# A change to a kernel

A Trainium2 kernel in raw Bass. Each change is traced through the code before it is run; then its result is given, and at the end why.

## The inputs

From the reference program:

~~~python
kernel_name = 'mk_adaln_ffn_d2_seqx_r4_91ae7b'
~~~

The reference program's inputs, by name, type and shape:

~~~text
x: float32 [32, 64, 1024]
cond_128: float32 [32, 128]
fside_S_0: float32 [64]
L0_cond_weight: float32 [64, 16, 9]
L0_cond_c_weight: float32 [64, 128]
L0_ffn_W: float32 [1024, 1024]
L0_ffn_b: float32 [1024]
L0_ffn_A: float32 [64, 1024]
L0_ffn_B: float32 [1024, 64]
L0_ffn_gate_w: float32 [4, 1024]
L0_ffn_gate_b: float32 [4]
L1_cond_W0: float32 [128, 128]
L1_cond_b0: float32 [128]
L1_cond_W1: float32 [128, 128]
L1_cond_b1: float32 [128]
L1_cond_W2: float32 [128, 8]
L1_cond_b2: float32 [8]
L1_cond_weight: float32 [8, 64, 64, 1]
L1_cond_bias_k: float32 [8, 64]
L1_ffn_W_base: float32 [1024, 1024]
L1_ffn_b_base: float32 [1024]
L1_ffn_W_router: float32 [8, 1024]
L1_ffn_b_router: float32 [8]
L1_ffn_lora_A: float32 [8, 1024, 16]
L1_ffn_lora_B: float32 [8, 16, 1024]
~~~

## The kernel

This version passes the check below. Parts that the changes do not touch are left out, as marked.

~~~python
from contextlib import ExitStack
import numpy as np
import concourse.bass as bass
from concourse import mybir
F32 = mybir.dt.float32
F32R = mybir.dt.float32r
ALU = mybir.AluOpType
ACT = mybir.ActivationFunctionType
AX_X = mybir.AxisListType.X
P = 128
NB, CH, D = 32, 64, 1024
TILES = NB * CH // P
PAIRS = TILES // 2
NCH = D // P
HK = NCH // 2
BANK = 512
GROUPS, TAPS, PAD = 4, 9, 4
GC = CH // GROUPS
POS = P // GC
QB = D // POS
QX = QB + 1
TOEP = 2 * POS + POS - 1
RANK = 64
RANKS = (8, 16, 32, 64)
HID0 = RANK + len(RANKS)
BIAS_HI, BIAS_LO = 64, 96
ROWS0 = BIAS_LO + 1
EXP, ER = 8, 16
HID1 = EXP * ER + EXP
W0COLS, W1COLS = D + HID0, D + HID1
FULL = 2
HALF = (432, 464)
PLAIN = (W0COLS - 2 * HALF[0], W1COLS - 2 * HALF[1])
REST = (D - 2 * HALF[0], D - 2 * HALF[1])
HMAX, PMAX = max(HALF), max(PLAIN)
# ... lines 36 to 39 left out
SLOTS = 7
P1, P2, P3, P4, P5, P6, P7 = range(7)
SUMS_AT = (T1, T3, T4, T2)
T_AT = {i: SUMS_AT.index(i) for i in SUMS_AT}
KMIX = 8
OQ = P // (2 * KMIX)
MIXES = CH // OQ
EMB = 128
WARM = 7
# ... lines 49 to 52 left out
PACK = PK_B0 + 2
RW_FS = 0
RW_GB = RW_FS + CH
RW_B2 = RW_GB + len(RANKS)
RW_RB = RW_B2 + KMIX
ROW = RW_RB + EXP
FR_C = ROW
FR_CW = FR_C + NB
FR_TAPS = FR_CW + CH
FRONT = FR_TAPS + GROUPS * 2 * P
AGG_PAIR, PREP_FIRST, PREP_LAST = 2, 3, 6
def layer(g):
    return g // PAIRS
def build(nc, x, xblk, front, wcat0, bcat0, bias0, wcat1, bcat1, b_base, pack, mixw, bias_k, out):
    x_t = x.rearrange("(t n) c h -> t (n c) h", n=2)
    out_t = out.rearrange("(t n) c h -> t (n c) h", n=2)
    def scratch(name, shape):
        return nc.dram_tensor(name, shape, F32, kind="Internal").ap()
# ... lines 71 to 75 left out
    with ExitStack() as ctx:
        def sb(name, shape, dt=F32):
            return ctx.enter_context(nc.sbuf_tensor(name, shape, dt))
        def bank(name):
            return ctx.enter_context(nc.psum_tensor(name, [P, BANK], F32))
        def sem(name):
            return ctx.enter_context(nc.semaphore(name))
        with (nc.sbuf_tensor("wb_raw", [P, SLOTS, HK, HMAX], F32) as wb_raw,
              nc.sbuf_tensor("wp_place", [P, NCH, 2, PMAX], F32) as wp_place,
              nc.sbuf_tensor("lb_place", [P, 2, D], F32) as lb_place):
# ... lines 86 to 91 left out
        with nc.sbuf_tensor("wb_rows", [P, SLOTS, HK, HMAX], F32) as wb_rows:
# ... lines 93 to 132 left out
        with nc.sbuf_tensor("w_raw", [P, NCH, W0COLS], F32) as w_raw:
# ... lines 134 to 136 left out
        with nc.sbuf_tensor("praw", [P, 4, HMAX], F32) as praw:
            pass
        prep_lo = sb("prep_lo", [P, 4, HMAX], F32R)
        with nc.sbuf_tensor("kernels_sb", [P, TILES * P], F32) as kernels_sb:
# ... lines 141 to 152 left out
        blk_loaded = [sem("blk_loaded0"), sem("blk_loaded1")]
        x_loaded = [sem(f"x_loaded{q}") for q in range(4)]
        x_stored = [sem(f"x_stored{q}") for q in range(4)]
        slot_loaded = [sem(f"slot_loaded{i}") for i in range(SLOTS)]
        wp_loaded, lb_loaded = sem("wp_loaded"), sem("lb_loaded")
        ctx_stored, aggb_stored, agg_stored = sem("ctx_stored"), sem("aggb_stored"), sem("agg_stored")
        prep_raw, prep_stored = sem("prep_raw"), sem("prep_stored")
        whi_done, wlo_done = sem("whi_done"), sem("wlo_done")
        t_sum = sem("t_sum")
        thi_done = {i: sem(f"thi_done{i}") for i in SUMS_AT}
        tlo_done = {i: sem(f"tlo_done{i}") for i in SUMS_AT}
        lbhi_done, lblo_done, bias_split = sem("lbhi_done"), sem("lblo_done"), sem("bias_split")
        ahi_done = [sem(f"ahi_done{i}") for i in range(4)]
        alo_done = [sem(f"alo_done{i}") for i in range(4)]
        s_sum = sem("s_sum")
        shi_done = [sem(f"shi_done{i}") for i in range(4)]
        slo_done = [sem(f"slo_done{i}") for i in range(4)]
        uthi_done, uthi_second, utlo_done = sem("uthi_done"), sem("uthi_second"), sem("utlo_done")
        prep_sum, phi_done, plo_done = sem("prep_sum"), sem("phi_done"), sem("plo_done")
        slot_hi = [sem(f"slot_hi{i}") for i in range(SLOTS)]
        slot_lo = [sem(f"slot_lo{i}") for i in range(SLOTS)]
        plain_hi, plain_lo = sem("plain_hi"), sem("plain_lo")
        rank_hi, rank_lo = sem("rank_hi"), sem("rank_lo")
        mix_done, sum_done = sem("mix_done"), sem("sum_done")
        dense0_done, b12_read = sem("dense0_done"), sem("b12_read")
        pl_done = sem("pl_done")
        p_done = [sem(f"p{i + 1}_done") for i in range(7)]
        c11_done, c12_done, c21_done, c22_done = sem("c11_done"), sem("c12_done"), sem("c21_done"), sem("c22_done")
        took_p1, took_p5, took_u2, took_w = sem("took_p1"), sem("took_p5"), sem("took_u2"), sem("took_w")
        fin11, fin12, fin21, fin22 = sem("fin11"), sem("fin12"), sem("fin21"), sem("fin22")
        finq = [sem("finq0"), sem("finq1")]
        x_biased = [sem(f"x_biased{q}") for q in range(4)]
        gate_op, gate_max, exp_done = sem("gate_op"), sem("gate_max"), sem("exp_done")
        gated, ut_done = sem("gated"), sem("ut_done")
        rest_half, hid_done = sem("rest_half"), sem("hid_done")
        consts = sem("consts")
        first_sum, first_hi, first_lo = sem("first_sum"), sem("first_hi"), sem("first_lo")
        ctx_terms, ctx_mm, ctx_sum = sem("ctx_terms"), sem("ctx_mm"), sem("ctx_sum")
        mlp_mm, mlp_h = sem("mlp_mm"), sem("mlp_h")
        att_op, att_exp, att_t, att_copied = sem("att_op"), sem("att_exp"), sem("att_t"), sem("att_copied")
        att_diag_done = sem("att_diag_done")
        agg_mm, agg_zero, agg_read = sem("agg_mm"), sem("agg_zero"), sem("agg_read")
        aggb_mm, aggb_copied = sem("aggb_mm"), sem("aggb_copied")
        block = ctx.enter_context(nc.Block())
        LAST = 2 * PAIRS - 1
        GATE0, GATE1 = 7, 6
        N_CONSTS = 9 + EXP
        CONVS = 2 * TILES
        def hi(part):
            return part.bitcast(F32)
        def region(q):
            return q // 2, *((0, BANK) if q % 2 == 0 else (BANK, D))
        def slot_b(part, i, l):
            return part[:, i, :, 0:HALF[l]]
        def slot_weights(i, l):
            if l == 1 and i == T2:
                return prep_hi[:, :, :], prep_lo[:, :, :]
            return slot_b(wb_hi, i, l), slot_b(wb_lo, i, l)
        def rows(q, g, a, b):
            if g == PAIRS - 1 and q % 2 == 1:
                at = FR_TAPS + BANK * (q // 2) + a - BANK
                return first_in[:, at:at + b - a]
            return (xs_turn if g == PAIRS else xs)[q // 2][:, a:b]
        def raw_block(kc, i):
            h = HALF[0]
            return w_raw[:, kc + HK * (i // 2), h * (i % 2):h * (i % 2) + h]
        def prep_block(i):
            return praw[:, i, :]
        def slot_part(part, i, n):
            return part[:, i, HK // 2 * n:HK // 2 * (n + 1), 0:HALF[1]]
        def plain_part(part, n):
            return part[:, HK * n:HK * (n + 1), 0:PLAIN[1]]
        def rank_part(part, n):
            return part[:, D // 2 * n:D // 2 * (n + 1)]
        def wide(s):
            return b_p[s][:, 0:2 * PMAX].rearrange("p (v c) -> p v c", v=2)
        def made(g):
            return g - FULL + 1
        def a_free(eng, op, g):
            if 1 <= g <= FULL:
                eng.wait_ge(dense0_done, 2 * g - 1 + op // 2)
            elif g > FULL:
                if op == A11:
                    eng.wait_ge(p_done[P1], made(g - 1))
                if op == A12:
                    eng.wait_ge(p_done[P2], made(g - 1))
                if op == A21:
                    eng.wait_ge(pl_done, 2 * g)
                if op == A22:
                    eng.wait_ge(p_done[P4], made(g - 1))
        S_ORDER = (S1, S3, S2, S4)
        @block.sync
        def _(sp):
            def load_blocks(T):
                if T < TILES:
                    sp.dma_start(blk[T % 2][:, :], xblk[T]).then_inc(blk_loaded[T % 2], 16)
                elif T < 2 * TILES:
                    sp.dma_start(blk[T % 2][:, 0:D], x1_t[T - TILES]).then_inc(blk_loaded[T % 2], 16)
            def load_rows(g):
                if g <= LAST:
                    l = layer(g)
                    src = (ctx_d, aggb_d)[l].rearrange("(g n) c -> g (n c)", n=4)[g - PAIRS * l]
                    sp.dma_start(ctx_row[:, :, :].rearrange("p t c -> p (t c)"),
                                 src.partition_broadcast(P)).then_inc(ctx_loaded, 16)
            def load_agg(g):
                if PAIRS <= g <= LAST:
                    t = 2 * (g - PAIRS)
                    sp.dma_start(agg[:, :, :], agg_d[t:t + 2].rearrange("t p c -> p t c")).then_inc(agg_loaded, 16)
            def load_w(k):
                sp.dma_start(w_raw[:, k, :], wcat0[:, k, :]).then_inc(w_loaded[k], 16)
            def load_x(q, g):
                l = layer(g)
                s, a, b = region(q)
                sp.dma_start(rows(q, g, a, b), (x_t, x1_t)[l][2 * (g - PAIRS * l) + s][:, a:b]).then_inc(x_loaded[q], 16)
            def store_x(q, g):
                l = layer(g)
                s, a, b = region(q)
                sp.dma_start((x1_t, out_t)[l][2 * (g - PAIRS * l) + s][:, a:b], rows(q, g, a, b)).then_inc(x_stored[q], 16)
            def stored(q, g):
                sp.wait_ge(x_stored[q], 16 * (g + 1))
            half = FR_TAPS + GROUPS * P
            sp.dma_start(first_in[:, FR_TAPS:half], front[:, FR_TAPS:half]).then_inc(s_taps[0], 16)
            sp.dma_start(first_in[:, half:], front[:, half:]).then_inc(s_taps[1], 16)
            sp.dma_start(first_in[:, 0:FR_TAPS], front[:, 0:FR_TAPS]).then_inc(s_front, 16)
            sp.dma_start(blk[0][:, GROUPS * QX:], xblk[0][:, GROUPS * QX:]).then_inc(blk_loaded[0], 16)
            sp.dma_start(blk[1][:, 0:GROUPS * QX], xblk[1][:, 0:GROUPS * QX]).then_inc(s_sample[1], 16)
            for k in range(4):
                load_w(k)
            sp.dma_start(blk[1][:, GROUPS * QX:], xblk[1][:, GROUPS * QX:]).then_inc(blk_loaded[1], 16)
            for k in range(4, NCH):
                load_w(k)
            sp.dma_start(pk[:, :], pack).then_inc(s_mlp, 16)
            sp.dma_start(bias_raw[BIAS_HI:ROWS0, :], bias0).then_inc(s_bias0, 16)
            sp.dma_start(xs[1][:, :], bcat0).then_inc(s_lb, 16)
            load_x(0, 0)
            load_x(1, 0)
            sp.wait_ge(mix_done, 2)
            load_blocks(2)
            sp.wait_ge(ctx_sum, 3)
            sp.dma_start(ctx_d, ctx_sb[:, :]).then_inc(ctx_stored, 16)
            sp.wait_ge(ctx_stored, 16)
            sp.wait_ge(sum_done, 4)
            load_rows(1)
            load_blocks(3)
            sp.wait_ge(bias_split, 1)
            sp.dma_start(mixw_sb[:, :, :], mixw).then_inc(s_mixw, 16)
            sp.wait_ge(lblo_done, 1)
            load_x(2, 0)
            load_x(3, 0)
            sp.wait_ge(finq[0], 1)
            sp.wait_ge(fin11, 1)
            store_x(0, 0)
            sp.wait_ge(fin12, 1)
            store_x(1, 0)
            sp.wait_ge(aggb_copied, 1)
            sp.dma_start(aggb_d, aggb_sb[:, :]).then_inc(aggb_stored, 16)
            stored(0, 0)
            load_x(0, 1)
            stored(1, 0)
            load_x(1, 1)
            sp.wait_ge(mix_done, 6)
            load_blocks(4)
            sp.wait_ge(mix_done, 8)
            load_blocks(5)
            sp.wait_ge(sum_done, 8)
            load_rows(2)
            sp.wait_ge(finq[1], 1)
            sp.wait_ge(fin21, 1)
            store_x(2, 0)
            sp.wait_ge(fin22, 1)
            store_x(3, 0)
            stored(2, 0)
            load_x(2, 1)
            stored(3, 0)
            load_x(3, 1)
            sp.wait_ge(aggb_stored, 16)
            for g in range(1, LAST + 1):
                turns = g == PAIRS - 1
                if g == AGG_PAIR + 1:
                    sp.wait_ge(agg_read, 4)
                    sp.dma_start(agg_d.rearrange("t p c -> p t c"),
                                 kernels_sb[:, :].rearrange("p (t c) -> p t c", c=P)).then_inc(agg_stored, 16)
                    sp.dma_start(bbase, b_base.partition_broadcast(P)).then_inc(s_bbase, 16)
                if g > 1:
                    sp.wait_ge(fin22, g)
                    store_x(3, g - 1)
                    sp.wait_ge(fin12, g)
                    store_x(1, g - 1)
                    if not turns:
                        stored(3, g - 1)
                        stored(1, g - 1)
                    if not turns and g != PAIRS:
                        load_x(3, g)
                        load_x(1, g)
                if g < LAST:
                    sp.wait_ge(mix_done, 2 * (2 * g + 2) + 2)
                    load_blocks(2 * g + 4)
                sp.wait_ge(fin11, g + 1)
                sp.wait_ge(finq[0], g + 1)
                store_x(0, g)
                stored(0, g)
                if g < LAST and not turns:
                    load_x(0, g + 1)
                if g < LAST:
                    sp.wait_ge(mix_done, 2 * (2 * g + 3) + 2)
                    load_blocks(2 * g + 5)
                    if g == PAIRS - 2:
                        load_x(3, g + 1)
                        load_x(1, g + 1)
                        sp.wait_ge(agg_stored, 16)
                    load_agg(g + 2)
                    sp.wait_ge(sum_done, 2 * (2 * g + 3) + 2)
                    load_rows(g + 2)
                if turns:
                    sp.wait_ge(p_done[P6], made(g))
                    for q in (0, 3, 1, 2):
                        load_x(q, g + 1)
                sp.wait_ge(fin21, g + 1)
                sp.wait_ge(finq[1], g + 1)
                store_x(2, g)
                stored(2, g)
                if g < LAST and not turns:
                    load_x(2, g + 1)
            sp.wait_ge(fin22, LAST + 1)
            store_x(3, LAST)
            sp.wait_ge(fin12, LAST + 1)
            store_x(1, LAST)
            for q in range(4):
                stored(q, LAST)
        @block.gpsimd
        def _(pool):
            pool.memset(ones[:, :], 1.0).then_inc(consts, 1)
            pool.memset(ident[:, :], 0.0).then_inc(consts, 1)
            pool.wait_ge(consts, 2)
            pool.affine_select(out=ident[:, :], in_=ident[:, :], compare_op=ALU.not_equal, fill=1.0, base=0,
                               pattern=[[-1, P]], channel_multiplier=1).then_inc(consts, 1)
            pool.affine_select(out=diag[:, :], in_=ones[:, 0:2 * OQ], compare_op=ALU.is_ge, fill=0.0, base=0,
                               pattern=[[-KMIX, 2 * OQ]], channel_multiplier=1).then_inc(consts, 1)
            pool.wait_ge(consts, 4)
            pool.affine_select(out=diag[:, :], in_=diag[:, :], compare_op=ALU.is_ge, fill=0.0, base=KMIX - 1,
                               pattern=[[KMIX, 2 * OQ]], channel_multiplier=-1).then_inc(consts, 1)
            for k in range(EXP):
                pool.memset(inv_k[:, k:k + 1], 1.0 / (k + 1)).then_inc(consts, 1)
            pool.memset(keep[:, 0:1], 1.0).then_inc(consts, 1)
            pool.wait_ge(consts, N_CONSTS - 3)
            pool.memset(hi(ut_lo[RANK:P, :, :]), 0.0).then_inc(consts, 1)
            pool.wait_ge(consts, N_CONSTS - 2)
            pool.memset(hi(ut_lo[BIAS_HI:BIAS_HI + 1, :, :]), 1.0).then_inc(consts, 1)
            pool.wait_ge(consts, N_CONSTS - 1)
            pool.memset(hi(ut_lo[BIAS_LO:BIAS_LO + 1, :, :]), 1.0).then_inc(consts, 1)
            pool.wait_ge(consts, N_CONSTS)
            def sums(g):
                n = 4 * (g - FULL)
                pool.wait_ge(alo_done[A21], g + 1)
                pool.wait_ge(alo_done[A22], g + 1)
                pool.tensor_tensor(mixed[:, A22, :, :], mixed[:, A21, :, :], mixed[:, A22, :, :], ALU.add).then_inc(s_sum, 1)
                pool.wait_ge(alo_done[A11], g + 1)
                pool.wait_ge(s_sum, n + 1)
                pool.tensor_tensor(mixed[:, A21, :, :], mixed[:, A11, :, :], mixed[:, A21, :, :], ALU.subtract).then_inc(s_sum, 1)
                pool.wait_ge(s_sum, n + 2)
                pool.tensor_tensor(mixed[:, A11, :, :], mixed[:, A22, :, :], mixed[:, A11, :, :], ALU.subtract).then_inc(s_sum, 1)
                pool.wait_ge(alo_done[A12], g + 1)
                pool.wait_ge(s_sum, n + 3)
                pool.tensor_tensor(mixed[:, A12, :, :], mixed[:, A12, :, :], mixed[:, A11, :, :], ALU.subtract).then_inc(s_sum, 1)
            def prep(g):
                n = 4 * (g - PREP_FIRST)
                pool.wait_ge(prep_raw, 32 * (g - PREP_FIRST + 1))
                pool.wait_ge(gated, 4 * (2 * g + 2))
                pool.tensor_tensor(prep_block(0), prep_block(1), prep_block(0), ALU.subtract).then_inc(prep_sum, 1)
                pool.tensor_tensor(prep_block(1), prep_block(3), prep_block(1), ALU.subtract).then_inc(prep_sum, 1)
                pool.wait_ge(prep_sum, n + 2)
                pool.tensor_tensor(prep_block(3), prep_block(3), prep_block(0), ALU.subtract).then_inc(prep_sum, 1)
                pool.wait_ge(prep_sum, n + 3)
                pool.tensor_tensor(prep_block(2), prep_block(2), prep_block(3), ALU.subtract).then_inc(prep_sum, 1)
            def add_base(q, g):
                if PAIRS <= g <= LAST:
                    s, a, b = region(q)
                    pool.wait_ge(x_loaded[q], 16 * (g + 1))
                    x_rows = rows(q, g, a, b)
                    pool.tensor_tensor(x_rows, x_rows, bbase[:, a:b], ALU.add).then_inc(x_biased[q], 1)
            pool.wait_ge(tlo_done[T2], HK)
            pool.wait_ge(tlo_done[T4], HK)
            pool.memset(kernels_sb[:, :], 0.0).then_inc(agg_zero, 1)
            for g in range(FULL, LAST + 1):
                if PREP_FIRST <= g <= PREP_LAST:
                    prep(g)
                if g == PAIRS:
                    pool.wait_ge(s_bbase, 16)
                    pool.wait_ge(gated, 4 * (2 * g + 2))
                    for q in (0, 3, 1, 2):
                        add_base(q, g)
                else:
                    add_base(2, g)
                    if g > PAIRS:
                        pool.wait_ge(gated, 4 * (2 * g + 2))
                    add_base(3, g)
                    add_base(1, g)
                if g + 1 != PAIRS:
                    add_base(0, g + 1)
                if g < LAST:
                    sums(g + 1)
        @block.scalar
        def _(act):
            def split_w(k):
                i = (B11, B21)[k // HK]
                h = HALF[0]
                act.wait_ge(w_loaded[k], 16)
                act.copy(wb_hi[:, i:i + 2, k % HK, 0:h],
                         w_raw[:, k, 0:2 * h].rearrange("p (i c) -> p i c", i=2)).then_inc(whi_done, 1)
                act.copy(wp_hi[:, k, 0:PLAIN[0]], w_raw[:, k, 2 * h:]).then_inc(whi_done, 1)
            T_MADE = {T1: 1, T3: 2, T2: 3, T4: 4}
            def split_t(i, kc):
                act.wait_ge(t_sum, 4 * kc + T_MADE[i])
                act.copy(wb_hi[:, i, kc, 0:HALF[0]], raw_block(kc, T_AT[i])).then_inc(thi_done[i], 1)
            def gelu(m):
                act.wait_ge(mlp_mm, m + 1)
                act.activation(hg[:, m, :], b_m[:, NB * m:NB * m + NB], ACT.Gelu,
                               bias=pk[:, PK_B0 + m:PK_B0 + m + 1]).then_inc(mlp_h, 1)
            def split_a(op, g):
                T = 2 * g + op // 2
                if layer(g) == 0:
                    act.wait_ge(sum_done, 2 * T + 2)
                else:
                    act.wait_ge(sum_done, 2 * T + 1 + op % 2)
                a_free(act, op, g)
                act.copy(a_hi[:, op, :, :], mixed[:, op, :, :]).then_inc(ahi_done[op], 1)
            S_AT = {S1: A22, S2: A11, S3: A21, S4: A12}
            S_USER = {S1: P5, S2: P6, S3: P7, S4: P3}
            def split_s(i, g):
                act.wait_ge(s_sum, 4 * (g - FULL) + S_ORDER.index(i) + 1)
                if g > FULL:
                    act.wait_ge(p_done[S_USER[i]], made(g - 1))
                else:
                    for t in (T1, T2, T3, T4):
                        act.wait_ge(tlo_done[t], HK)
                act.copy(s_hi[:, i, :, :], mixed[:, S_AT[i], :, :]).then_inc(shi_done[i], 1)
            def split_ut(T):
                s, g = T % 2, T // 2
                act.wait_ge(ut_done, T + 1)
                if g > 0:
                    act.wait_ge((c12_done, c22_done)[s], g)
                act.copy(ut_hi[:, s, :], b_u[:, P * s:P * s + P]).then_inc(uthi_done, 1)
                if T < TILES:
                    act.copy(ut_lo[0:RANK, s, :], b_u[0:RANK, P * s:P * s + P]).then_inc(uthi_second, 1)
            def gate_exp(T):
                if T < TILES:
                    act.wait_ge(gate_max, T + 1)
                    act.activation(ex[:, :], sc[:, 0:4], ACT.Exp, bias=st[:, 0:1],
                                   accum_out=st[:, 1:2]).then_inc(exp_done, 1)
            def prep_load(g):
                if g > PREP_FIRST:
                    act.wait_ge(prep_stored, 32 * (g - PREP_FIRST))
                kc = g - PREP_FIRST
                for n in range(2):
                    act.dma_start(praw[:, 2 * n:2 * n + 2, :].rearrange("p b c -> p (b c)"),
                                  wcat1[:, kc + HK * n, 0:2 * HMAX]).then_inc(prep_raw, 16)
            PREP_MADE = (1, 2, 4, 3)
            def prep_split(b, g):
                n = g - PREP_FIRST
                act.wait_ge(prep_sum, 4 * n + PREP_MADE[b])
                if g == PREP_FIRST:
                    act.wait_ge(agg_stored, 16)
                else:
                    act.wait_ge(prep_stored, 32 * n)
                act.copy(prep_hi[:, b, :], prep_block(b)).then_inc(phi_done, 1)
            def prep_store(g):
                kc = g - PREP_FIRST
                act.wait_ge(plo_done, 4 * (kc + 1))
                n = 4 if g < PREP_LAST else SUMS_AT.index(T2)
                for dst, part in zip(ts_d, (prep_hi, prep_lo)):
                    act.dma_start(dst[0:n, :, kc, :].rearrange("s p c -> p s c"), hi(part[:, 0:n, :])).then_inc(prep_stored, 16)
            def place_kernels(half):
                act.wait_ge(agg_zero, 1)
                act.wait_ge(agg_mm, half + 1)
                src = b_m[:, :].rearrange("p (o t) -> p t o", t=TILES)
                dst = kernels_sb[:, :].rearrange("p (t n o) -> p t n o", t=TILES, n=2)
                for n in range(2):
                    rows_ = slice(CH * n, CH * n + CH)
                    act.copy(dst[rows_, :, n, CH // 2 * half:CH // 2 * (half + 1)], src[rows_]).then_inc(agg_read, 1)
            def load_slot(i, product):
                act.wait_ge(p_done[product], made(PAIRS - 1))
                if i in SUMS_AT:
                    act.wait_ge(prep_stored, 32 * (PREP_LAST - PREP_FIRST + 1))
                    for src, part in zip(ts_d, slot_weights(i, 1)):
                        act.dma_start(hi(part), src[SUMS_AT.index(i)]).then_inc(slot_loaded[i], 16)
                else:
                    first = HK * (i in (B21, B22))
                    at = HALF[1] * (i == B22)
                    act.dma_start(slot_b(wb_raw, i, 1), wcat1[:, first:first + HK, at:at + HALF[1]]).then_inc(slot_loaded[i], 16)
            def load_home():
                act.wait_ge(prep_stored, 32 * (PREP_LAST - PREP_FIRST + 1))
                for src, part in zip(ts_d, (prep_hi, prep_lo)):
                    act.dma_start(hi(part[:, 0:HK - 1, :]), src[SUMS_AT.index(T2)][:, 0:HK - 1, :]).then_inc(slot_loaded[T2], 16)
            def split_slot(i):
                act.wait_ge(slot_loaded[i], 16)
                for n in range(2):
                    act.copy(slot_part(wb_hi, i, n), slot_part(wb_raw, i, n)).then_inc(slot_hi[i], 1)
            def split_plain():
                act.wait_ge(wp_loaded, 16)
                for n in range(2):
                    act.copy(plain_part(wp_hi, n), plain_part(wp_raw, n)).then_inc(plain_hi, 1)
            def split_rank():
                act.wait_ge(lb_loaded, 16)
                for n in range(2):
                    act.copy(rank_part(lb_hi, n), rank_part(lb_raw, n)).then_inc(rank_hi, 1)
            act.dma_start(blk[0][:, 0:GROUPS * QX], xblk[0][:, 0:GROUPS * QX]).then_inc(s_sample[0], 16)
            act.dma_start(bk[:, :], bias_k).then_inc(s_mlp, 16)
            split_w(0)
            act.wait_ge(sum_done, 1)
            act.wait_ge(first_sum, 1)
            act.copy(a_hi[:, A11, 0, :], mixed[:, A11, 0, :]).then_inc(first_hi, 1)
            act.copy(a_hi[:, A11, 1:, :], mixed[:, A11, 1:, :]).then_inc(ahi_done[A11], 1)
            for k in range(1, 4):
                split_w(k)
            split_a(A12, 0)
            for k in range(4, NCH):
                split_w(k)
            split_a(A21, 0)
            split_a(A22, 0)
            act.wait_ge(s_lb, 16)
            act.copy(lb_hi[:, :], xs[1][:, :]).then_inc(lbhi_done, 1)
            act.wait_ge(s_bias0, 16)
            act.copy(lb_lo[BIAS_HI:ROWS0, :], bias_raw[BIAS_HI:ROWS0, :]).then_inc(lbhi_done, 1)
# ... lines 576 to 669 left out
        def _(dve):
            def split_w_main(k):
                i = (B11, B21)[k // HK]
                h = HALF[0]
                dve.wait_ge(whi_done, 2 * k + 1)
                dve.tensor_tensor(wb_lo[:, i:i + 2, k % HK, 0:h], w_raw[:, k, 0:2 * h].rearrange("p (i c) -> p i c", i=2),
                                  hi(wb_hi[:, i:i + 2, k % HK, 0:h]), ALU.subtract).then_inc(wlo_done, 1)
            def split_w_plain(k):
                dve.wait_ge(whi_done, 2 * k + 2)
                dve.tensor_tensor(wp_lo[:, k, 0:PLAIN[0]], w_raw[:, k, 2 * HALF[0]:],
                                  hi(wp_hi[:, k, 0:PLAIN[0]]), ALU.subtract).then_inc(wlo_done, 1)
            def split_w(k):
                split_w_main(k)
                split_w_plain(k)
            def split_t(i, kc):
                dve.wait_ge(thi_done[i], kc + 1)
                dve.tensor_tensor(wb_lo[:, i, kc, 0:HALF[0]], raw_block(kc, T_AT[i]), hi(wb_hi[:, i, kc, 0:HALF[0]]),
                                  ALU.subtract).then_inc(tlo_done[i], 1)
            def t_sums(kc):
                dve.tensor_tensor(raw_block(kc, 0), raw_block(kc, 1), raw_block(kc, 0), ALU.subtract).then_inc(t_sum, 1)
                dve.tensor_tensor(raw_block(kc, 1), raw_block(kc, 3), raw_block(kc, 1), ALU.subtract).then_inc(t_sum, 1)
                dve.wait_ge(t_sum, 4 * kc + 1)
                dve.tensor_tensor(raw_block(kc, 3), raw_block(kc, 3), raw_block(kc, 0), ALU.subtract).then_inc(t_sum, 1)
                dve.wait_ge(t_sum, 4 * kc + 3)
                dve.tensor_tensor(raw_block(kc, 2), raw_block(kc, 2), raw_block(kc, 3), ALU.subtract).then_inc(t_sum, 1)
            def first_sums():
                dve.tensor_tensor(mixed[:, A22, :, :], mixed[:, A21, :, :], mixed[:, A22, :, :], ALU.add).then_inc(s_sum, 1)
                dve.tensor_tensor(mixed[:, A21, :, :], mixed[:, A11, :, :], mixed[:, A21, :, :], ALU.subtract).then_inc(s_sum, 1)
                dve.wait_ge(s_sum, 1)
                dve.tensor_tensor(mixed[:, A11, :, :], mixed[:, A22, :, :], mixed[:, A11, :, :], ALU.subtract).then_inc(s_sum, 1)
                dve.wait_ge(s_sum, 3)
                dve.tensor_tensor(mixed[:, A12, :, :], mixed[:, A12, :, :], mixed[:, A11, :, :], ALU.subtract).then_inc(s_sum, 1)
            def prep_split(b, g):
                n = 4 * (g - PREP_FIRST)
                dve.wait_ge(phi_done, n + (1, 2, 4, 3)[b])
                dve.wait_ge(prep_sum, n + 4)
                dve.tensor_tensor(prep_lo[:, b, :], prep_block(b), hi(prep_hi[:, b, :]), ALU.subtract).then_inc(plo_done, 1)
            def split_slot(i, n):
                dve.wait_ge(slot_hi[i], n + 1)
                dve.tensor_tensor(slot_part(wb_lo, i, n), slot_part(wb_raw, i, n), hi(slot_part(wb_hi, i, n)),
                                  ALU.subtract).then_inc(slot_lo[i], 1)
            def split_plain():
                for n in range(2):
                    dve.wait_ge(plain_hi, n + 1)
                    dve.tensor_tensor(plain_part(wp_lo, n), plain_part(wp_raw, n), hi(plain_part(wp_hi, n)),
                                      ALU.subtract).then_inc(plain_lo, 1)
            def split_rank():
                for n in range(2):
                    dve.wait_ge(rank_hi, n + 1)
                    dve.tensor_tensor(rank_part(lb_lo, n), rank_part(lb_raw, n), hi(rank_part(lb_hi, n)),
                                      ALU.subtract).then_inc(rank_lo, 1)
            def mix_bank(T, n):
                if T < 2:
                    return (b_m, b_w)[n]
                if T < 2 * FULL + 2:
                    return ((b_m, b_x), (b_y, b_m))[T % 2][n]
                return ((b_m, b_y), (b_m, b_z))[T % 2][n]
# ... lines 727 to 746 left out
            def split_a(op, g):
                dve.wait_ge(ahi_done[op], g + 1)
                dve.tensor_tensor(a_lo[:, op, :, :], mixed[:, op, :, :], hi(a_hi[:, op, :, :]),
                                  ALU.subtract).then_inc(alo_done[op], 1)
            S_AT = {S1: A22, S2: A11, S3: A21, S4: A12}
            def split_s(i, g):
                dve.wait_ge(shi_done[i], made(g))
                dve.tensor_tensor(s_lo[:, i, :, :], mixed[:, S_AT[i], :, :], hi(s_hi[:, i, :, :]),
                                  ALU.subtract).then_inc(slo_done[i], 1)
            def split_ut(T):
                s = T % 2
                src = b_u[:, P * s:P * s + P]
                dve.wait_ge(uthi_done, T + 1)
                if T < TILES:
                    dve.tensor_tensor(ut_hi[RANK:P, s, :], src[RANK:P, :], hi(ut_hi[RANK:P, s, :]),
                                      ALU.subtract).then_inc(utlo_done, 1)
                else:
                    dve.tensor_tensor(ut_lo[:, s, :], src, hi(ut_hi[:, s, :]), ALU.subtract).then_inc(utlo_done, 1)
            def hidden(T):
                l = layer(T // 2)
                both = wide(T % 2)[:, :, REST[l]:PLAIN[l]]
                dve.wait_ge(pl_done, T + 1)
                if T < 2 * FULL:
                    return both[:, 0, :]
                if T > 2 * FULL:
                    dve.wait_ge(gated, 4 * T)
                total = hid_sb[:, 0:PLAIN[l] - REST[l]]
                dve.tensor_reduce(total, both.rearrange("p v c -> p c v"), AX_X, ALU.add).then_inc(hid_done, 1)
                dve.wait_ge(hid_done, T - 2 * FULL + 1)
                return total
            def gate0(T):
                links = [0]
                def link(ins):
                    links[0] += 1
                    ins.then_inc(gate_op, 1)
                    dve.wait_ge(gate_op, GATE0 * T + links[0])
# ... lines 783 to 804 left out
                def link(ins):
                    links[0] += 1
                    ins.then_inc(gate_op, 1)
                    dve.wait_ge(gate_op, n0 + links[0])
# ... lines 809 to 821 left out
            def gate(T):
                if T < TILES:
                    gate0(T)
                else:
                    gate1(T)
            def take(src, q, g, done, columns=None):
                l = layer(g)
                s, a, _ = region(q)
                n = columns or HALF[l]
                b = a + n
                if l == 0:
                    dve.wait_ge(x_loaded[q], 16 * (g + 1))
                else:
                    dve.wait_ge(x_biased[q], g - PAIRS + 1)
                x_rows = rows(q, g, a, b)
                dve.tensor_tensor(x_rows, src[:, 0:n], x_rows, ALU.add).then_inc(done, 1)
# ... lines 838 to 868 left out
            def first_rows(t):
                dve.wait_ge(ctx_mm, 2 * t + 1)
                dve.tensor_tensor(ctx_row[:, t, :].rearrange("p (n c) -> p n c", c=CH),
                                  b_z[:, P * (t + 1):P * (t + 2)].rearrange("p (n c) -> p n c", c=CH),
                                  rw[:, RW_FS:RW_FS + CH].unsqueeze(1).to_broadcast([P, 2, CH]), ALU.add).then_inc(ctx_sum, 1)
            def first_half(q):
                dve.wait_ge(mix_done, 2)
                dve.tensor_tensor(mixed[:, q, :, CH:P],
                                  mix_bank(0, 1)[:, 4 * CH * q:4 * CH * (q + 1)].rearrange("p (a c) -> p a c", c=CH),
                                  ctx_row[:, 0:1, CH:P].to_broadcast([P, HK, CH]),
                                  ALU.add).then_inc((first_sum, sum_done)[q], 1)
# ... lines 880 to 934 left out
            def finish_first(s, g):
                dve.wait_ge((c11_done, c21_done)[s], g + 1)
                dve.wait_ge(finq[s], g + 1)
                take((b_x, b_z)[s], 2 * s, g, (fin11, fin21)[s], BANK)
            def finish_second(s, g):
                dve.wait_ge((c12_done, c22_done)[s], g + 1)
                dve.wait_ge(finq[s], g + 1)
                take((b_y, b_w)[s], 2 * s + 1, g, (fin12, fin22)[s], BANK)
            def finish(s, g):
                take_plain(s, g)
                finish_first(s, g)
                finish_second(s, g)
# ... lines 947 to 990 left out
            def take_first(g):
                dve.wait_ge(p_done[P1], made(g))
                take(b_x, 0, g, took_p1)
# ... lines 994 to 1094 left out
            def mix_half(T, b, dst_bank):
                s = T % 2
                pe.wait_ge(blk_loaded[s], 16 * (T // 2) + 16)
                pe.wait_ge(agg_loaded, 16 * (T // 2 - PAIRS) + 16)
                for c in range(HK):
                    k = HK * b + c
                    ins = pe.matmul(dst_bank[:, c * P:(c + 1) * P], blk[s][:, k * P:(k + 1) * P], agg[:, s, :],
                                    start=True, stop=True)
                ins.then_inc(mix_done, 1)
            def mixture(T, n, dst_bank):
                if T < TILES:
                    conv_half(T, n, dst_bank)
                else:
                    mix_half(T, n, dst_bank)
# ... lines 1109 to 1143 left out
            def product_a(g, n, dst_bank, op, i, first=True):
                product(g, n, dst_bank, a_hi[:, op, :, :], a_lo[:, op, :, :], i, first)
            def product_s(g, n, dst_bank, op, i, first=True, between=None):
                pe.wait_ge(slo_done[op], made(g))
                product(g, n, dst_bank, s_hi[:, op, :, :], s_lo[:, op, :, :], i, first, between)
            def turn_u(T):
                s = T % 2
                pe.wait_ge(gated, 4 * T + 4)
                if T > 0:
                    pe.wait_ge(utlo_done, T)
                    pe.wait_ge(uthi_second, min(T, TILES))
                pe.transpose(b_u[:, P * s:P * s + P], u_sb[:, s, :], ident[:, :]).then_inc(ut_done, 1)
# ... lines 1156 to 1169 left out
            def mlp(m, rhs):
                w = pk[:, PK_W0 + EMB * m:PK_W0 + EMB * (m + 1)]
                pe.matmul(b_m[:, NB * m:NB * m + NB], w, rhs, start=True, stop=True).then_inc(mlp_mm, 1)
            def keep_warm(count):
                for _ in range(count):
                    pe.matmul(b_y[:, 0:P], ones[:, :], ones[:, :], start=True, stop=True)
# ... lines 1176 to 1215 left out
            def rank0(T):
                s = T % 2
                banks = (first, second)[s]
                lora(T, banks[1], 0, BANK, (c11_done, c21_done)[s])
                lora(T, banks[2], BANK, D, (c12_done, c22_done)[s])
# ... lines 1221 to 1271 left out
            def first_rows(t):
                pe.wait_ge(ctx_terms, t + 1)
                pe.matmul(b_z[:, P * (t + 1):P * (t + 2)], ones[:, :], u_sb[:, t, :], start=True,
                          stop=True).then_inc(ctx_mm, 1)
# ... lines 1276 to 1299 left out
            def aggregate(half):
                pe.wait_ge(s_mixw, 16)
                pe.wait_ge(att_diag_done, 2)
                for m in range(MIXES // 2):
                    ins = pe.matmul(b_m[:, m * P:(m + 1) * P], mixw_sb[:, MIXES // 2 * half + m, :],
                                    att_diag[:, :, :].rearrange("p o t -> p (o t)"), start=True, stop=True)
                ins.then_inc(agg_mm, 1)
# ... lines 1307 to 1368 left out
                def rank22():
                    pe.wait_ge(fin21, g + 1)
                    lora(t2, b_x, BANK, D, c22_done)
# ... lines 1372 to 1377 left out
_OUT = (NB, CH, D)
def _layout(inp):
# ... lines 1380 to 1388 left out
    def halves_first(w, h):
        return np.concatenate([w[0:h], w[BANK:BANK + h], w[h:BANK], w[BANK + h:]])
# ... lines 1391 to 1400 left out
    front = np.concatenate([np.tile(rows, (P, 1)), a["cond_128"].T, a["L0_cond_c_weight"].T,
# ... lines 1402 to 1409 left out
def kernel(**inputs):
    import concourse.bacc as bacc
    from concourse.bass_utils import run_bass_kernel_spmd
    nc = bacc.Bacc("TRN2", target_bir_lowering=False, num_devices=1, dynamic_dma_scratch_size=1024)
    arrays, aps = {}, {}
    for name, a in _layout(inputs).items():
        a = np.ascontiguousarray(a)
        arrays[f"in_{name}"] = a
        aps[name] = nc.dram_tensor(f"in_{name}", a.shape, mybir.dt.from_np(a.dtype), kind="ExternalInput").ap()
    out = nc.dram_tensor("out_dram", _OUT, F32, kind="ExternalOutput").ap()
    build(nc, out=out, **aps)
    return run_bass_kernel_spmd(nc, [arrays], core_ids=[0]).results[0]["out_dram"]
~~~

## The check

Each version is built for the chip and then run in the instruction-level simulator with its race detector on. The run must end, and the outputs must be finite and agree with the reference within bounds. A version can fail by a data race, a semaphore race, a deadlock, NaN or inf, wrong values, a read of memory that it has not written, or a refusal by the build. The simulator fills memory that was never written with NaN and refuses most reads of bytes that still belong to an earlier tile.

## Change 1, to the kernel above

~~~diff
--- before.py
+++ after.py
@@ -350,8 +350,8 @@
                 sp.wait_ge(fin11, g + 1)
                 sp.wait_ge(finq[0], g + 1)
                 store_x(0, g)
-                stored(0, g)
                 if g < LAST and not turns:
+                    stored(0, g)
                     load_x(0, g + 1)
                 if g < LAST:
                     sp.wait_ge(mix_done, 2 * (2 * g + 3) + 2)
@@ -365,13 +365,15 @@
                     load_rows(g + 2)
                 if turns:
                     sp.wait_ge(p_done[P6], made(g))
-                    for q in (0, 3, 1, 2):
+                    for q in (0, 3, 1):
                         load_x(q, g + 1)
                 sp.wait_ge(fin21, g + 1)
                 sp.wait_ge(finq[1], g + 1)
+                if turns:
+                    load_x(2, g + 1)
                 store_x(2, g)
-                stored(2, g)
                 if g < LAST and not turns:
+                    stored(2, g)
                     load_x(2, g + 1)
             sp.wait_ge(fin22, LAST + 1)
             store_x(3, LAST)
~~~

### Trace

1. The diff by hunks, all on the sync queue.
 - Hunk 1: `stored(0, g)` moves under `if g < LAST and not turns`, so it vanishes at g=7 and g=15. It touches `x_stored[0]` and the reads of `rows(0, g)`.
 - Hunk 2a: the turn loop `(0, 3, 1, 2)` becomes `(0, 3, 1)`.
 - Hunk 2b: `load_x(2, g + 1)` at the turn now follows the waits on `fin21` and `finq[1]`, before `store_x(2, g)`.
 - Hunk 2c: `stored(2, g)` vanishes at g=7 and g=15.

2. Constants: TILES=16, PAIRS=8, LAST=15, and `turns` holds at g=7 only. For g=1: `store_x(0,1)`, wait `x_stored[0]`>=32, `load_x(0,2)`, the same as before. A middle trip g=10 waits 176 and then loads g=11. Only 7 and 15 need study.

3. Does `load_x(0, 8)` overwrite what `store_x(0, 7)` still reads? `rows(0,7,...)` has q even, so it is `xs[0][:,0:512]`. `rows(0,8,...)` has g == PAIRS, so it is `xs_turn[0][:,0:512]`. Where `xs_turn` lies is in a left-out part. The old code already loaded `xs_turn[1]` for q=2 before `store_x(2,7)`. For q=0 the old order had the wait, so an alias of `xs_turn[0]` onto `xs[0]` cannot be excluded from a printed allocation. However, `load_x(1,8)` and `load_x(3,8)` are issued ahead of `store_x(2,7)`, and the separate name selected only at this g points to separate bytes. Residual doubt only.

4. Who next writes `xs[0][:,0:512]`? `load_x(0,9)` at g=8, after `store_x(0,8)` and `stored(0,8)`, which waits `x_stored[0]`>=144. Nine stores (g=0..8) give exactly 9*16=144, so 144 needs all sixteen increments of the g=7 store too. That closes the write-after-read for q=0. For q=2, `stored(2,8)` likewise waits 144 before `load_x(2,9)`.

5. Two stores can now be in flight on `x_stored[0]`, and the DMA page of the Trainium skill warns that a shared semaphore can let an early wait pass on a later DMA's increments. Is there such an early wait? The printed sync code has none at 128 any more; the next is 144, the whole total, which no subset can meet. No printed line on another engine waits on `x_stored`; left-out lines of scalar and vector are not guessed at.

6. DRAM side. `store_x(0,7)` writes `x1_t[14][:,0:512]` and `store_x(2,7)` writes `x1_t[15][:,0:512]`. Their readers are `load_blocks(30)` and `load_blocks(31)`, issued at g=13, and `load_x(0,15)` and `load_x(2,15)` at g=14. All follow `stored(0,8)` and `stored(2,8)` on the same queue, whose full counts mean landed data.

7. Sources of the turn loads: `load_x(2,8)` reads `x1_t[1][:,0:512]`, written by `store_x(2,0)`, and `stored(2,0)` was waited before `load_x(2,1)`. Similarly `stored(0,0)`, `stored(1,0)` and `stored(3,0)` cover the other three.

8. Can the later `load_x(2,8)` form a cycle? It needs `fin21`>=8 and `finq[1]`>=8. `finish_first(1,7)` waits `c21_done`, `finq[1]` and `x_loaded[2]`>=128, which is `load_x(2,7)` issued at g=6. Its consumer is the pool's `add_base(2,8)`, the last of `(0, 3, 1, 2)` at g=8; `sums(8)` was issued in the pool's g=7 trip, before it. What stands behind it is `add_base(0,9)` and `sums(9)`, work for pair 9. The rows of pair 8 for q=0, 3, 1 are biased first and their loads are not moved. In ordinary trips, `load_x(2,g+1)` also follows `fin21`, and the pool puts `add_base(2,g)` first, so the vector stream cannot require q=2 of the next pair before `fin21` of this one in those trips. The full vector order at the turn is left out.

9. The moved load's destination: `xs_turn[1][:,0:512]` is written later than before, still behind `p_done[P6]`>=6, so its earlier users stay ordered. `store_x(2,7)` reads `xs[1][:,0:512]`, a different name.

10. End: at g=15 both waits go. The closing `for q in range(4): stored(q, LAST)` waits 256 on each, and 16 stores give 256. No load follows into those rows.

11. Weighing: no fault follows from the printed lines. The riskiest access is `load_x(0,9)` into `xs[0]` against the unwaited `store_x(0,7)`, closed by `stored(0,8)` at the full 144. The remaining doubt is a hidden `x_stored` waiter or the hidden place of `xs_turn`. The forecast is a pass.

Verdict before the run: it passes the check (chance of passing: 87 in 100).

### Result

The version passed the check. It also gave the right result on a Trainium2 chip.

## Why change 1 passed

A near version failed with a semaphore race:

~~~text
SemaphoreRace: SP (I-272) increments semaphore 124:x_loaded2 from 128 to 144 and is not ordered after DVE (I-2634)'s wait for it >= 128, which can be met by SP (I-253) (incremented it to 128) and also by this update: on hardware the wait may pass after either.
~~~

From that version to this one:

~~~diff
--- before.py
+++ after.py
@@ -366,8 +366,10 @@
                 if turns:
                     sp.wait_ge(p_done[P6], made(g))
-                    for q in (0, 3, 1, 2):
+                    for q in (0, 3, 1):
                         load_x(q, g + 1)
                 sp.wait_ge(fin21, g + 1)
                 sp.wait_ge(finq[1], g + 1)
+                if turns:
+                    load_x(2, g + 1)
                 store_x(2, g)
                 if g < LAST and not turns:
~~~

The delicate place is the turn, g=7, where `load_x(2, g + 1)` raises `x_loaded[2]` from 128 to 144. The vector engine's `take` for pair 7 waits `dve.wait_ge(x_loaded[q], 16 * (g + 1))`, that is 128. A second DMA's increment must not be able to meet that wait.

In this version `sp.wait_ge(fin21, g + 1)` precedes the load. The printed `take` that raises `fin21` is the one in `finish_first`, and it stands behind its own wait for `x_loaded[2]`, which is 128 for pair 7. The calls made at g=7 are left out, so it is inferred that `fin21` reaches 8 only after such a take. `sp.wait_ge(finq[1], g + 1)` also precedes it, likely covering the take in the left-out `take_plain`.

The near version kept q=2 in `for q in (0, 3, 1, 2)`, ahead of both waits. Its message names exactly this pair: SP (I-272), 128 to 144, not ordered after DVE (I-2634)'s wait, which SP (I-253), likely `load_x(2, 7)`, should meet. The rule comes from the message.

The original kernel has the same early q=2 load but still had `stored(0, g)` at g=7. That wait on a store's completion is likely what protected it. No printed semaphore chain links it to the q=2 take.

The trace in hindsight. The forecast was right, but its reasons miss the main risk. Step 8 quotes the deciding facts, `fin21`>=8 and `x_loaded[2]`>=128, yet asks only about a cycle; the semaphore race is never tested. It also states as fact that `finish_first(1,7)` is what runs for pair 7, though no printed line calls it at g=7. Step 11 is false: "The remaining doubt is a hidden `x_stored` waiter or the hidden place of `xs_turn`". The near run shows another, the increment of `x_loaded[2]` from 128 to 144. Its counts recount correctly: `made(7)` is 6, nine stores give 144, sixteen give 256. Step 3 rested on a guess from the name `xs_turn`, and steps 5 and 8 left hidden lines open. The pass settles for the checker the alias, a hidden `x_stored` waiter and a cycle; the chip run gave the right result.

To carry over. When a completion wait is removed or a DMA load moved on a queue, check besides the buffer that the load's increment comes after every consumer's wait for the previous count, or after the increments which that wait counted, here through a semaphore such as `fin21` raised after that wait.
